# A change to a kernel

A Trainium2 kernel in raw Bass. Each change is traced through the code before it is run; then its result is given, and at the end why.

## The inputs

From the reference program:

~~~python
kernel_name = 'mk_hybrid_d1_jaxref_r8_3efc69'
~~~

The reference program's inputs, by name, type and shape:

~~~text
L0_attn_a_x: float32 [16, 256, 128]
L0_attn_a_Wq: float32 [128, 128]
L0_attn_a_bq: float32 [128]
L0_attn_a_Wk: float32 [128, 128]
L0_attn_a_bk: float32 [128]
L0_attn_a_Wv: float32 [128, 128]
L0_attn_a_bv: float32 [128]
L0_attn_a_Wo: float32 [128, 128]
L0_attn_a_bo: float32 [128]
L0_attn_a_nrope_freq: float32 [1]
L0_attn_b_attn_w: float32 [384, 128]
L0_attn_b_attn_b: float32 [384]
L0_attn_b_out_w: float32 [128, 128]
L0_attn_b_out_b: float32 [128]
L0_ffn_w1_w: float32 [512, 128]
L0_ffn_w1_s: float32 [512]
L0_ffn_w2_w: float32 [512, 128]
L0_ffn_w2_s: float32 [512]
L0_ffn_h1_w: float32 [512, 512]
L0_ffn_h1_s: float32 [512]
L0_ffn_h2_w: float32 [512, 512]
L0_ffn_h2_s: float32 [512]
L0_ffn_w3_w: float32 [128, 512]
L0_ffn_w3_s: float32 [128]
~~~

## The kernel

This version passes the check below. Parts that the changes do not touch are left out, as marked.

~~~python
from contextlib import ExitStack
import concourse.bass as bass
import numpy as np
from concourse import mybir
F32 = mybir.dt.float32
F32R = mybir.dt.float32r
BF16 = mybir.dt.bfloat16
I32 = mybir.dt.int32
ALU = mybir.AluOpType
ACT = mybir.ActivationFunctionType
AX = mybir.AxisListType
P = 128
B, T, E = 16, 256, 128
SEQS = 2
TOK = SEQS * T
TILES = TOK // P
BLOCKS = B * T // TOK
HID = 512
KC = HID // P
WCOLS = 2 * HID + 2 * KC * HID + KC * E
# ... lines 21 to 30 left out
SCALE_B = DB**-0.5
# ... lines 32 to 34 left out
for _name, _n in (("s1", KC), ("s2", KC), ("h1s", KC), ("h2s", KC), ("bq", 1), ("bqr", 1), ("bk", 1), ("bkr", 1),
# ... lines 36 to 39 left out
class Block:
    def __init__(self, pair, odd):
        self.pair, self.odd = pair, odd
        self.t = 2 * pair + odd
    def after(self, n):
        return Block(self.pair + (self.odd + n) // 2, (self.odd + n) % 2)
# ... lines 46 to 48 left out
def build(nc, io, layers=("A", "F", "B", "F")):
    ctx = ExitStack()
    with ctx:
        scope = [ctx]
        def sb(name, shape, dt=F32):
            return scope[-1].enter_context(nc.sbuf_tensor(name, shape, dt))
        def sem(name):
            return ctx.enter_context(nc.semaphore(name))
        banks = [ctx.enter_context(nc.psum_tensor(f"bank{i}", [P, 512], F32)) for i in range(5)]
        banks3 = ctx.enter_context(nc.psum_tensor("banks3", [P, 3, 512], F32))
# ... lines 59 to 69 left out
        xnT = [sb(f"xnT{i}", [P, TOK]) for i in range(2)]
        def col(name, i=0):
            at, _ = COLS[name]
            return cols[:, at + i:at + i + 1]
# ... lines 74 to 96 left out
        class Norm:
# ... lines 98 to 104 left out
            def dve(self, dve, b, first):
                t = b.t
                for s in range(TILES):
                    nc.vector.bn_stats(stats[:, s, :], X[:, bass.ds(TILES * t + s, 1), :]).then_inc(self.stats, 1)
                dve.drain()
                for s in range(TILES):
                    nc.vector.bn_aggr(mv[:, s, :], stats[:, s, :]).then_inc(self.moments, 1)
                dve.wait_ge(self.rstd, t + 1)
                if not first:
                    dve.wait_ge(self.read, t)
                for s in range(TILES):
                    nc.vector.tensor_scalar(xn[:, s, :], X[:, bass.ds(TILES * t + s, 1), :], mv[:, s, 0:1],
                                            rstd[:, s:s + 1], ALU.subtract, ALU.mult).then_inc(self.xn, 1)
            def pool(self, pool, b):
                t = b.t
                pool.wait_ge(self.moments, TILES * (t + 1))
                nc.gpsimd.tensor_tensor(veps[:, :], mv[:, :, 1], eps_t[:, :], ALU.add).then_inc(self.veps, 1)
                pool.wait_ge(self.veps, t + 1)
                pool.wait_ge(self.xn, TILES * t)
                nc.gpsimd.tensor_tensor(rstd[:, :], veps[:, :], mhalf[:, :], ALU.pow).then_inc(self.rstd, 1)
            def pe(self, pe, b, bank):
                pe.wait_ge(self.xn, TILES * (b.t + 1))
                for s in range(TILES):
                    last = nc.tensor.transpose(bank[:, s * P:(s + 1) * P], xn[:, s, :], ident[:, :])
                last.then_inc(self.read, 1)
# ... lines 130 to 142 left out
        def run_odd(engine, body):
            body(engine, Block(0, 0), False, True)
            with engine.Fori(0, BLOCKS // 2 - 1) as i:
                body(engine, Block(i, 1), True, True)
                body(engine, Block(i + 1, 0), True, True)
            body(engine, Block(BLOCKS // 2 - 1, 1), True, False)
        def attention_a(x_ready_before):
# ... lines 150 to 153 left out
            qT = [sb(f"a_qT{i}", [P, TOK]) for i in range(2)]
            kT = [sb(f"a_kT{i}", [P, TOK]) for i in range(2)]
            v = [sb(f"a_v{i}", [P, TILES, E]) for i in range(2)]
            turned = sb("a_turned", [P, TOK])
            straight = sb("a_straight", [P, TOK])
# ... lines 159 to 164 left out
            oT = sb("a_oT", [P, TOK])
# ... lines 166 to 173 left out
            norm = Norm("a")
# ... lines 175 to 201 left out
            s_done = sem("a_x_updated")
# ... lines 203 to 208 left out
            def pool_tables(pool):
# ... lines 210 to 212 left out
                nc.gpsimd.tensor_tensor(tcol[:, 3:4], tcol[:, 2:3], col("exponent"), ALU.pow).then_inc(s_tab, 1)
            def act_tables(act):
                act.wait_ge(s_in, 32)
                nc.scalar.activation(tcol[:, 0:1], col("freq"), ACT.Exp, scale=-1.0).then_inc(s_taba, 1)
# ... lines 217 to 219 left out
            def dve_tables(dve):
# ... lines 221 to 240 left out
                nc.vector.tensor_scalar(S[:, :], tab[0][:, :], col("sign"), 2.0, ALU.mult, ALU.mult).then_inc(s_tr, 1)
                nc.vector.tensor_scalar(tab[1][:, :], tab[3][:, :], col("spatial"), -2.0,
# ... lines 243 to 245 left out
            def pe_T(pe, n):
                pe.wait_ge(s_ro, 2 * n.t)
                norm.pe(pe, n, misc[0])
            def pe_proj(pe, n, which):
                t = n.t
                xT = xnT[n.odd][:, :]
# ... lines 252 to 266 left out
            def pe_scores(pe, b, n):
# ... lines 268 to 272 left out
                at = slice(64 * h, 64 * h + 64)
                for qt in range(2):
                    last = mm(score[n % 2][:, qt * T:(qt + 1) * T],
                              qT[b.odd][at, s * T + qt * P:s * T + (qt + 1) * P],
                              kT[b.odd][at, s * T:(s + 1) * T])
# ... lines 278 to 287 left out
            def pe_pv(pe, b, n):
# ... lines 289 to 293 left out
                for kc in range(2):
                    last = mm(o_bank[64 * h:64 * h + 64, s * T:(s + 1) * T],
                              v[b.odd][:, 2 * s + kc, 64 * h:64 * h + 64], probT[n % 2][:, kc, :],
                              start=kc == 0, stop=kc == 1)
                last.then_inc(s_pv, 1)
            def pe_out(pe, b):
                pe.wait_ge(s_oc, b.t + 1)
                pe.wait_ge(s_done, b.t)
                token_major(y_bank, oT, wA[:, WO, :]).then_inc(s_y, 1)
            def pe_body(pe, b, before, more):
                n = b.after(1)
# ... lines 305 to 307 left out
                if more:
# ... lines 309 to 312 left out
                if more:
                    pe_proj(pe, n, "q")
                pe_scores(pe, b, 3)
                if more:
# ... lines 317 to 319 left out
                if more:
# ... lines 321 to 323 left out
                if more:
                    pe_proj(pe, n, "kr")
                pe_pv(pe, b, 3)
                if more:
                    pe_proj(pe, n, "v")
                pe_out(pe, b)
            def pe_program(pe):
# ... lines 331 to 333 left out
                norm.pe(pe, first, misc[0])
                for which in ("q", "qr", "k", "kr", "v"):
                    pe_proj(pe, first, which)
                run_odd(pe, pe_body)
            def act_xT(act, n):
                act.wait_ge(norm.read, n.t + 1)
                nc.scalar.activation(xnT[n.odd][:, :], misc[0][:, :], ACT.Copy).then_inc(s_xT, 1)
            def act_exp(act, b, n):
# ... lines 342 to 344 left out
                for qt in range(2):
                    last = nc.scalar.activation(prob[n % 2][:, qt, :], score[n % 2][:, qt * T:(qt + 1) * T], ACT.Exp,
                                                bias=nm[n % 2][:, qt:qt + 1], scale=SCALE_A,
# ... lines 348 to 355 left out
            def act_body(act, b, before, more):
                act_exp(act, b, 0)
                act_exp(act, b, 1)
                act_probT(act, b, 0)
                if more:
                    act_xT(act, b.after(1))
                act_exp(act, b, 2)
                act_probT(act, b, 1)
                act_exp(act, b, 3)
                act_probT(act, b, 2)
                act_probT(act, b, 3)
            def act_program(act):
                act_xT(act, Block(0, 0))
                nc.scalar.preload_act_table(ACT.Exp)
                run_odd(act, act_body)
            def as_seqs(ap):
                return ap.rearrange("p (s t) -> p s t", s=SEQS)
            def dve_rope(dve, n, which):
                t = n.t
                k = which in ("k", "kr")
                if which in ("q", "k"):
                    dve.wait_ge(s_k if k else s_q, t + 1)
                    dve.wait_ge(s_ro, 2 * t + k)
                    nc.vector.scalar_tensor_tensor(
                        out=as_seqs(straight[:, :]), in0=as_seqs(misc[1][:, :]), scalar=col("bk" if k else "bq"),
                        in1=C[:, :].unsqueeze(1).to_broadcast([P, SEQS, T]), op0=ALU.add, op1=ALU.mult).then_inc(s_st, 1)
                else:
                    dve.wait_ge(s_kr if k else s_qr, t + 1)
                    nc.vector.scalar_tensor_tensor(
                        out=as_seqs(turned[:, :]), in0=as_seqs(misc[0][:, :]), scalar=col("bkr" if k else "bqr"),
                        in1=S[:, :].unsqueeze(1).to_broadcast([P, SEQS, T]), op0=ALU.add, op1=ALU.mult).then_inc(s_tu, 1)
            def dve_v(dve, n):
                dve.wait_ge(s_v, n.t + 1)
                nc.vector.tensor_tensor(v[n.odd][:, :, :], tiles_of(misc[1]), row4("bv"), ALU.add).then_inc(s_vr, 1)
# ... lines 390 to 403 left out
            def dve_body(dve, b, before, more):
                n = b.after(1)
                if more:
                    norm.dve(dve, n, False)
                dve_max(dve, b, 0)
                dve_max(dve, b, 1)
                dve_normalise(dve, b, 0)
                dve_max(dve, b, 2)
                dve_normalise(dve, b, 1)
                if more:
                    dve_rope(dve, n, "q")
                dve_max(dve, b, 3)
                dve_normalise(dve, b, 2)
                if more:
                    dve_rope(dve, n, "qr")
                    dve_rope(dve, n, "k")
                dve_normalise(dve, b, 3)
                if more:
                    dve_rope(dve, n, "kr")
                dve.wait_ge(s_pv, UNITS * (b.t + 1))
                dve.wait_ge(s_y, b.t)
                nc.vector.tensor_copy(oT[:, :], o_bank[:, :]).then_inc(s_oc, 1)
                if more:
                    dve_v(dve, n)
                dve.wait_ge(s_y, b.t + 1)
                dve.wait_ge(s_bo, b.t + 1)
                nc.vector.tensor_tensor(xblk(b.t), tiles_of(y_bank), xblk(b.t), ALU.add).then_inc(s_done, 1)
            def dve_program(dve):
                first = Block(0, 0)
                dve.wait_ge(s_x0, 16)
                norm.dve(dve, first, True)
# ... lines 435 to 439 left out
                run_odd(dve, dve_body)
            def pool_rope(pool, n):
                t = n.t
                for k, (out, have) in enumerate(((qT, 1), (kT, 2))):
                    pool.wait_ge(s_st, 2 * t + have)
                    pool.wait_ge(s_tu, 2 * t + have)
                    nc.gpsimd.tensor_tensor(out[n.odd][:, :], straight[:, :], turned[:, :], ALU.add).then_inc(s_ro, 1)
            def pool_body(pool, b, before, more):
                if more:
                    norm.pool(pool, b.after(1))
                nc.gpsimd.tensor_tensor(xblk(b.t), xblk(b.t), row4("bo"), ALU.add).then_inc(s_bo, 1)
                if more:
                    pool_rope(pool, b.after(1))
            def pool_program(pool):
                first = Block(0, 0)
                norm.pool(pool, first)
                pool_rope(pool, first)
                run_odd(pool, pool_body)
            return Stage(done=s_done, sp=[sp_program], act=[act_tables, act_program],
                                   dve=[dve_tables, dve_program], pool=[pool_tables, pool_program], pe=[pe_program])
        ffn = {}
        def ffn_weights():
# ... lines 462 to 465 left out
            s_w = [sem(f"f_weights_loaded{i}") for i in range(2)]
            s_hi = sem("f_weights_hi")
            s_lo = sem("f_weights_lo")
            sc = sb("f_scales", [P, 2, KC])
            s_sc = sem("f_scales_ready")
            n = WCOLS // piece
            some = sb("f_lo_in_piece", [P, WCOLS // piece])
            some_row = sb("f_lo_in_row", [P, 1])
            ones = sb("f_ones", [P, 1])
            flag = sb("f_lo_anywhere", [1, 1], I32)
            s_sm = sem("f_lo_counted")
            s_cnt = sem("f_lo_summed")
            s_all = sem("f_lo_total")
            s_flag = sem("f_lo_flag_ready")
            def sp_split(sp):
                for i in range(n):
                    if i >= 2:
                        sp.wait_ge(s_sm, i - 1)
                    sp.dma_start(stage[:, i % 2, :], io["wF"][:, i * piece:(i + 1) * piece]).then_inc(s_w[i % 2], 16)
            def pool_split(pool):
                for i in range(n):
                    at = slice(i * piece, (i + 1) * piece)
                    pool.wait_ge(s_hi, i + 1)
                    nc.gpsimd.tensor_tensor(wlo[:, at], stage[:, i % 2, :], whi[:, at].bitcast(F32),
                                            ALU.subtract).then_inc(s_lo, 1)
            def act_split(act):
                for i in range(n):
                    act.wait_ge(s_w[i % 2], 16 * (i // 2 + 1))
                    nc.scalar.activation(whi[:, i * piece:(i + 1) * piece], stage[:, i % 2, :],
                                         ACT.Copy).then_inc(s_hi, 1)
            def dve_split(dve):
                dve.wait_ge(s_in, 32)
                s1, s2 = COLS["s1"][0], COLS["s2"][0]
                nc.vector.tensor_scalar_mul(sc[:, 0, :], cols[:, s1:s1 + KC], 0.5).then_inc(s_sc, 1)
                dve.wait_ge(s_sc, 1)
                nc.vector.tensor_tensor(sc[:, 1, :], sc[:, 0, :], cols[:, s2:s2 + KC], ALU.mult).then_inc(s_sc, 1)
                for i in range(n):
                    dve.wait_ge(s_lo, i + 1)
                    nc.vector.tensor_scalar(stage[:, i % 2, :], wlo[:, i * piece:(i + 1) * piece].bitcast(F32), 0.0, None,
                                            ALU.not_equal, ALU.add, accum_out=some[:, i:i + 1]).then_inc(s_sm, 1)
                nc.vector.memset(ones[:, :], 1.0).then_inc(s_sc, 1)
                dve.wait_ge(s_sm, n)
                nc.vector.reduce_sum(some_row[:, :], some[:, :], AX.X).then_inc(s_cnt, 1)
                dve.wait_ge(s_all, 1)
                nc.vector.tensor_copy(flag[:, :], banks[0][0:1, 0:1]).then_inc(s_flag, 1)
            def pe_split(pe):
                pe.wait_ge(s_cnt, 1)
                pe.wait_ge(s_sc, 3)
                mm(banks[0][0:1, 0:1], some_row[:, :], ones[:, :]).then_inc(s_all, 1)
            ffn.update(flag=flag, s_flag=s_flag, whi=whi, wlo=wlo, s_lo=s_lo, n=n, sc=sc, s_sc=s_sc)
            at = 0
            for name, k, m in (("w1", 1, HID), ("w2", 1, HID), ("h1", KC, HID), ("h2", KC, HID), ("w3", KC, E)):
                ffn[name] = [w[:, at:at + k * m].rearrange("p (k m) -> p k m", k=k) for w in (whi, wlo)]
                at += k * m
            return Stage(sp=[sp_split], act=[act_split], dve=[dve_split], pool=[pool_split], pe=[pe_split])
# ... lines 521 to 527 stand in the diff
            ffn["u"] = [sb(f"{F}_gate{i}", [P, TOK]) for i in range(2)]
            ffn["hf"] = [sb(f"{F}_hidden{i}", [P, TOK]) for i in range(2)]
            ffn["gf"] = [sb(f"{F}_gelu{i}", [P, TOK]) for i in range(2)]
            ffn["y"] = sb(f"{F}_y", [P, TILES, E])
            norm = Norm(F)
            xhi, xlo = ffn["xn"]
            hhi, hlo = ffn["h"]
            g1hi, g1lo = ffn["g1"]
            g2hi, g2lo = ffn["g2"]
            th, uu, hf, gf, y, sc = (ffn[k] for k in ("th", "u", "hf", "gf", "y", "sc"))
            t_bank = banks[0]
            a_bank, b_bank = banks[1:3], banks[3:5]
            z_bank = [banks3[:, 0, :], banks3[:, 1, :]]
            y_bank = banks3[:, 2, :]
            s_xhi = sem(f"{F}_xn_hi")
            s_xlo = sem(f"{F}_xn_lo")
            s_ab = sem(f"{F}_gate_products")
            s_th = sem(f"{F}_tanh")
            s_u = sem(f"{F}_gate")
            s_hf = [sem(f"{F}_hidden{i}") for i in range(2)]
            s_hhi = sem(f"{F}_hidden_hi")
            s_hlo = [sem(f"{F}_hidden_lo{i}") for i in range(2)]
            s_z = sem(f"{F}_products")
            s_gf = sem(f"{F}_gelu")
            s_ghi = [sem(f"{F}_gelu_hi{i}") for i in range(2)]
            s_glo = [sem(f"{F}_gelu_lo{i}") for i in range(2)]
            s_y = sem(f"{F}_projected")
            s_ys = sem(f"{F}_scaled")
            s_done = sem(f"{F}_x_updated")
            GENERAL = ((0, 0), (0, 1), (1, 0))
            WHOLE = ((0, 0), (0, 1))
            def product(out, w, x, kcs, sl, parts):
                terms = [(w[i][:, kc, sl], x[j][kc]) for kc in range(kcs) for i, j in parts]
# ... lines 561 to 591 stand in the diff
                    pe.wait_ge(s_glo[slot], 4 * t + 4)
                for s in range(TILES):
                    terms = [((g2hi, g2lo)[j][:, kc, s * P:(s + 1) * P], ffn["w3"][i][:, kc, :]) for kc in range(KC)
                             for i, j in parts]
                    for n, (l, r) in enumerate(terms):
# ... lines 597 to 612 stand in the diff
                if x_before is not None:
                    pe.wait_ge(x_before, BLOCKS)
                pe.wait_ge(ffn["s_lo"], ffn["n"])
                pe.wait_ge(ffn["s_flag"], 1)
                norm.pe(pe, Block(0, 0), t_bank)
                with pe.If(pe.value_load(ffn["flag"][0:1, 0:1], min_val=0, max_val=P * WCOLS) > 0):
                    pe_blocks(pe, GENERAL)
                with pe.Else():
                    pe_blocks(pe, WHOLE)
# ... lines 622 to 656 stand in the diff
                                        ALU.subtract).then_inc(s_xlo, 1)
            def dve_gates(dve, n):
                t = n.t
                for c in range(KC):
                    slot = c % 2
                    dve.wait_ge(s_th, KC * t + c + 1)
                    nc.vector.scalar_tensor_tensor(out=uu[slot][:, :], in0=th[slot][:, :], scalar=1.0,
                                                   in1=a_bank[slot][:, :], op0=ALU.add, op1=ALU.mult).then_inc(s_u, 1)
                    dve.wait_ge(s_u, KC * t + c + 1)
                    dve.wait_ge(s_hlo[slot], 2 * t + c // 2)
# ... lines 667 to 687 stand in the diff
                else:
                    dve.wait_ge(s_x0, 16)
                    dve.wait_ge(s_x1, 16)
                norm.dve(dve, Block(0, 0), True)
# ... lines 692 to 724 stand in the diff
            wB = sb("wB", [P, 4, E])
            WQ, WK, WV, WO = range(4)
            REP = 2 * DB
            ident_b = sb("b_ident", [P, P], BF16)
            mask = sb("b_mask", [P, GROUPS, P], BF16)
            qs = [sb(f"b_queries{i}", [P, GROUPS, TOK], F32R) for i in range(2)]
            kz = [sb(f"b_keys{i}", [P, HB, TOK], F32R) for i in range(2)]
            va = [sb(f"b_values{i}", [P, TILES, HB, REP]) for i in range(2)]
            split = {k: sb(f"b_{k}", [P, TOK], F32R) for k in ("q_hi", "q_lo", "k_hi", "k_lo")}
            prob = [sb(f"b_prob{i}", [P, 3, P]) for i in range(2 * GROUPS)]
            seg = sb("b_segment_max", [P, GROUPS, SEQS, 3 * GROUPS])
            mx = sb("b_max", [P, TILES, GROUPS, GROUPS])
            nmT = sb("b_negative_max", [HB, TOK], F32R)
            o_sb = sb("b_o", [P, GROUPS, TOK])
            oT = sb("b_oT", [P, TOK])
            den = sb("b_den", [P, TOK])
            constant_rows = (oT[0:DB, :], den[0:DB, :])
            inv = sb("b_inv", [P, TOK])
            oTn = sb("b_oTn", [P, TOK])
            SLOTS = QUART // DB
            q_dram = [nc.dram_tensor(f"b_q_dram{i}", (HB, SLOTS, DB, TOK), F32) for i in range(2)]
            k_dram = [nc.dram_tensor(f"b_k_dram{i}", (HB, SLOTS, DB, TOK), F32) for i in range(2)]
            o_dram = nc.dram_tensor("b_o_dram", (GROUPS, P, TOK), F32)
            first_pass = banks3
            second_pass = banks[0:2]
            o_bank = banks[2:4]
            misc = banks[4]
            norm = Norm("b")
            s_w = sem("b_weights_loaded")
            s_c = sem("b_constants_ready")
            s_cp = sem("b_masks_ready")
            s_i = sem("b_constant_rows_stored")
            s_xT = sem("b_xnT_ready")
            s_q, s_k, s_v = sem("b_q_product"), sem("b_k_product"), sem("b_v_product")
            s_hi, s_lo, s_vr = sem("b_hi_ready"), sem("b_lo_ready"), sem("b_v_ready")
            s_st = [sem(f"b_rows_stored{i}") for i in range(2)]
            s_ld = [[sem(f"b_rows_loaded{g}_{i}") for i in range(2)] for g in range(GROUPS)]
            s_p1 = sem("b_first_scores")
            s_red = sem("b_segments_reduced")
            s_mx = sem("b_max_ready")
            s_mt = sem("b_max_transposed")
            s_nm = sem("b_negative_max_ready")
            s_ml = [sem(f"b_max_rows_loaded{i}") for i in range(2)]
            s_p2 = sem("b_second_scores")
            s_ex = sem("b_exponentials")
            s_ms = sem("b_masked")
            s_turn = sem("b_mask_turn")
            s_pv = [sem(f"b_values_weighted{i}") for i in range(2)]
            s_oc = [sem(f"b_output_copied{i}") for i in range(2)]
            s_os = sem("b_output_stored")
            s_ol = sem("b_output_loaded")
            s_inv = sem("b_inverse_denominator")
            s_on = sem("b_output_normalised")
            s_y = sem("b_projected")
            s_bo = sem("b_bias_added_to_x")
            s_done = sem("b_x_updated")
# ... lines 781 to 786 left out
            def pe_T(pe, n):
                wait(pe, s_nm, n.t - 1)
                norm.pe(pe, n, misc)
            def pe_q(pe, n):
                pe.wait_ge(s_xT, n.t + 1)
                project(misc, wB[:, WQ, :], xnT[n.odd][:, :]).then_inc(s_q, 1)
            def pe_k(pe, n):
                pe.wait_ge(s_lo, 2 * n.t + 1)
                project(misc, wB[:, WK, :], xnT[n.odd][:, :]).then_inc(s_k, 1)
            def pe_v(pe, n, ks):
                pe.wait_ge(s_lo, ks)
                token_major(misc, xnT[n.odd], wB[:, WV, :]).then_inc(s_v, 1)
# ... lines 799 to 801 left out
            def pe_first(pe, m, n):
                g, s = group(n)
                if s == 0:
                    pe.wait_ge(s_ld[g][m.odd], LOADS * (m.pair + 1))
                pe.wait_ge(s_red, STEPS * m.t + n)
                at = s * T
                q, k = qs[m.odd], kz[m.odd][:, g * GROUPS:(g + 1) * GROUPS, :]
# ... lines 809 to 821 left out
            def pe_second(pe, b, n, j):
                g, s = group(n)
                u = GROUPS * n + j
                slot = j % 2
                wait(pe, s_ex, UNITS * b.t + u - 1)
                at = s * T
                k, q = kz[b.odd][:, g * GROUPS + j, :], qs[b.odd][:, g, :]
                mm(second_pass[slot][:, 0:T], k[:, at:at + P], q[:, at:at + T])
                mm(second_pass[slot][:, T:T + P], k[:, at + P:at + T], q[:, at + P:at + T]).then_inc(s_p2, 1)
            def pe_values(pe, b, n):
# ... lines 832 to 836 left out
                for kc in range(2):
                    for j in range(GROUPS):
                        pr = prob[GROUPS * (n % 2) + j]
                        last = mm(o_bank[n % 2][QUART * j:QUART * j + REP, kc * P:T],
                                  va[b.odd][:, 2 * s + kc, g * GROUPS + j, :],
                                  pr[:, 2:3, :] if kc else pr[:, 0:2, :], start=kc == 0, stop=kc == 1)
                last.then_inc(s_pv[n % 2], 1)
            def pe_body(pe, b, before, one, two):
                n1, n2 = b.after(1), b.after(2)
                for n in range(STEPS):
                    if n == 0:
                        pe.wait_ge(s_ml[b.odd], 16 * GROUPS * (b.pair + 1))
                    pe_second(pe, b, n, 0)
                    pe_second(pe, b, n, 1)
                    if one and (n, 0) in P1_AT:
                        pe_first(pe, n1, P1_AT[n, 0])
                    pe_second(pe, b, n, 2)
                    pe_second(pe, b, n, 3)
                    if one and (n, 1) in P1_AT:
                        pe_first(pe, n1, P1_AT[n, 1])
                    if n:
                        pe_values(pe, b, n - 1)
                    if two and n == 0:
                        pe_T(pe, n2)
                    if two and n == 1:
                        pe_q(pe, n2)
                    if two and n == 2:
                        pe_k(pe, n2)
                    if one and n == 3:
                        pe_v(pe, n1, 2 * (b.t + 3) if two else 2 * (b.t + 2))
                    if before and n == 4:
                        if one:
                            pe.wait_ge(s_vr, b.t + 2)
                        pe_out(pe, b.after(-1))
                    if one and n == 6:
                        if before:
                            pe.wait_ge(s_done, b.t)
                        else:
                            pe.wait_ge(s_vr, b.t + 2)
                        pe_maxT(pe, n1)
                pe_values(pe, b, STEPS - 1)
            def pe_program(pe):
# ... lines 879 to 885 left out
                for n in (b0, b1):
                    if n is b1:
                        pe.wait_ge(s_lo, 2)
                    norm.pe(pe, n, misc)
# ... lines 890 to 896 left out
                run_two(pe, pe_body)
                pe_out(pe, Block(BLOCKS // 2 - 1, 1))
            def act_xT(act, n):
                act.wait_ge(norm.read, n.t + 1)
                nc.scalar.activation(xnT[n.odd][:, :], misc[:, :], ACT.Copy).then_inc(s_xT, 1)
            def act_hi(act, n, k):
                act.wait_ge(s_k if k else s_q, n.t + 1)
                wait(act, s_st[1 - n.odd], 96 * (n.pair + n.odd))
                nc.scalar.activation(split["k_hi" if k else "q_hi"][:, :], misc[:, :], ACT.Identity,
                                     bias=col("bk_b" if k else "bq_b")).then_inc(s_hi, 1)
            def act_exp(act, b, n, j):
# ... lines 908 to 911 left out
                nc.scalar.activation(prob[u % (2 * GROUPS)][:, :, :],
                                     second_pass[j % 2][:, 0:3 * P].rearrange("p (c q) -> p c q", c=3), ACT.Exp,
                                     scale=SCALE_B).then_inc(s_ex, 1)
# ... lines 915 to 921 left out
            def act_max(act, m):
                act.wait_ge(s_mt, m.t + 1)
                wait(act, s_ml[1 - m.odd], 16 * GROUPS * (m.pair + m.odd))
                nc.scalar.activation(nmT[:, :], misc[0:HB, :], ACT.Copy, scale=-1.0).then_inc(s_nm, 1)
                act.wait_ge(s_nm, m.t + 1)
                act.wait_ge(s_p1, STEPS * (m.t + 1))
                for j in range(GROUPS):
                    row = QUART * j + 3 * DB
                    act.dma_start(qs[m.odd][row:row + 1, :, :].bitcast(F32),
                                  nmT[GROUPS * j:GROUPS * (j + 1), :].bitcast(F32))\
                        .then_inc(s_ml[m.odd], 16)
            def act_body(act, b, before, one, two):
                n1, n2 = b.after(1), b.after(2)
                for n in range(STEPS):
                    for j in range(GROUPS):
                        act_exp(act, b, n, j)
                    if n:
                        act_out(act, b, n - 1)
                    if two and n == 0:
                        act_xT(act, n2)
                    if two and n == 1:
                        act_hi(act, n2, 0)
                    if two and n == 2:
                        act_hi(act, n2, 1)
                    if one and n == 6:
                        act_max(act, n1)
                act_out(act, b, STEPS - 1)
            def act_program(act):
# ... lines 950 to 955 left out
                run_two(act, act_body)
            def dve_lo(dve, n, k):
                dve.wait_ge(s_hi, 2 * n.t + k + 1)
                hi, lo = (split[("k_" if k else "q_") + part] for part in ("hi", "lo"))
                nc.vector.scalar_tensor_tensor(out=lo[:, :], in0=misc[:, :], scalar=col("bk_b" if k else "bq_b"),
                                               in1=hi[:, :].bitcast(F32), op0=ALU.add,
                                               op1=ALU.subtract).then_inc(s_lo, 1)
            def dve_v(dve, n):
                dve.wait_ge(s_v, n.t + 1)
                nc.vector.tensor_tensor(
                    va[n.odd][:, :, :, 0:DB], misc[:, :].rearrange("p (s h d) -> p s h d", s=TILES, h=HB),
# ... lines 967 to 988 left out
            def dve_down(dve, b):
                dve.wait_ge(s_y, b.t + 1)
                dve.wait_ge(s_bo, b.t + 1)
                nc.vector.tensor_tensor(xblk(b.t), tiles_of(misc), xblk(b.t), ALU.add).then_inc(s_done, 1)
            def dve_body(dve, b, before, one, two):
                n1, n2 = b.after(1), b.after(2)
                if two:
                    norm.dve(dve, n2, False)
                for n in range(STEPS):
                    if one and (n, 0) in P1_AT:
                        dve_first(dve, n1, P1_AT[n, 0])
                    if one and (n, 1) in P1_AT:
                        dve_first(dve, n1, P1_AT[n, 1])
                    if two and n == 1:
                        dve_lo(dve, n2, 0)
                    if two and n == 2:
                        dve_lo(dve, n2, 1)
                    if one and n == 3:
                        dve_v(dve, n1)
                    if before and n == 3:
                        dve_out(dve, b.after(-1))
                    if before and n == 4:
                        dve_down(dve, b.after(-1))
                if one:
                    dve_max(dve, n1)
            def dve_program(dve):
# ... lines 1015 to 1030 left out
                for n in (Block(0, 0), Block(0, 1)):
                    norm.dve(dve, n, n.t == 0)
# ... lines 1033 to 1038 left out
                run_two(dve, dve_body)
# ... lines 1040 to 1049 left out
            def pool_body(pool, b, before, one, two):
                if two:
                    norm.pool(pool, b.after(2))
                if before:
                    nc.gpsimd.tensor_tensor(xblk(b.t - 1), xblk(b.t - 1), row4("bo_b"), ALU.add).then_inc(s_bo, 1)
                for n in range(STEPS):
                    pool_mask(pool, b, n)
            def pool_program(pool):
# ... lines 1058 to 1066 left out
                norm.pool(pool, Block(0, 0))
                norm.pool(pool, Block(0, 1))
                run_two(pool, pool_body)
# ... lines 1070 to 1077 left out
            def sp_rows(sp, n, v, fresh):
                if not fresh:
                    for g in range(GROUPS):
                        sp.wait_ge(s_ld[g][n.odd], v["loaded"])
                for name, dram, parts in (("q", q_dram, ("hi", "lo", "hi")), ("k", k_dram, ("hi", "hi", "lo"))):
                    sp.wait_ge(s_lo, v[f"{name}_lo"])
                    for c, part in enumerate(parts):
                        sp.dma_start(dram[n.odd].ap()[:, c, :, :], split[f"{name}_{part}"][:, :].bitcast(F32))\
                            .then_inc(s_st[n.odd], 16)
                sp.wait_ge(s_st[n.odd], v["stored"])
                for g in range(GROUPS):
                    if not fresh:
                        sp.wait_ge(s_p2, v["used"][g])
                    heads = slice(g * GROUPS, (g + 1) * GROUPS)
                    sp.dma_start(qs[n.odd][:, g, :].bitcast(F32),
                                 q_dram[n.odd].ap()[heads].rearrange("j c d t -> (j c d) t")).then_inc(s_ld[g][n.odd], 16)
                    for j in range(GROUPS):
                        sp.dma_start(kz[n.odd][QUART * j:QUART * (j + 1), g * GROUPS + j, :].bitcast(F32),
                                     k_dram[n.odd].ap()[g * GROUPS + j].rearrange("c d t -> (c d) t"))\
                            .then_inc(s_ld[g][n.odd], 16)
# ... lines 1098 to 1100 left out
            def sp_out(sp, b, v):
                for slot in range(2):
                    sp.wait_ge(s_oc[slot], v["copied"])
# ... lines 1104 to 1109 left out
            def sp_body(sp, b, before, one, two):
                out_at = out_values(sp, b.after(-1)) if before else None
                rows_at = rows_values(sp, b.after(2)) if two else None
                if before:
                    sp_out(sp, b.after(-1), out_at)
                if two:
                    sp_rows(sp, b.after(2), rows_at, False)
            def sp_program(sp):
# ... lines 1118 to 1128 left out
                run_two(sp, sp_body)
                last = Block(BLOCKS // 2 - 1, 1)
                sp_out(sp, last, out_values(sp, last))
            return Stage(done=s_done, sp=[sp_program], act=[act_program], dve=[dve_program],
                                   pool=[pool_program], pe=[pe_program])
        def run_two(engine, body):
            last = BLOCKS // 2 - 1
            body(engine, Block(0, 0), False, True, True)
            with engine.Fori(0, last - 1) as i:
                body(engine, Block(i, 1), True, True, True)
                body(engine, Block(i + 1, 0), True, True, True)
            body(engine, Block(last - 1, 1), True, True, True)
            body(engine, Block(last, 0), True, True, False)
            body(engine, Block(last, 1), True, False, False)
        def sp_load_rest(sp):
            sp.dma_start(X[:, TILES:, :], x_dram[:, TILES:, :]).then_inc(s_x1, 16)
        def sp_store(sp):
            for t in range(BLOCKS):
                sp.wait_ge(done, t + 1)
                at = slice(TILES * t, TILES * (t + 1))
# ... lines 1149 to 1152 left out
        for k, kind in enumerate(layers):
            if kind == "F" and split not in stages:
# ... lines 1155 to 1191 left out
def host_layout(d):
# ... lines 1193 to 1205 left out
    per = lambda v: v.reshape(KC, P).T
# ... lines 1207 to 1229 left out
~~~

## The check

Each version is built for the chip and then run in the instruction-level simulator with its race detector on. The run must end, and the outputs must be finite and agree with the reference within bounds. A version can fail by a data race, a semaphore race, a deadlock, NaN or inf, wrong values, a read of memory that it has not written, or a refusal by the build. The simulator fills memory that was never written with NaN and refuses most reads of bytes that still belong to an earlier tile. The race detector takes semaphore waits and drains, with what follows from them, as order. Queue order serves between TensorE's matmuls and transposes, except in the row-tile case below; on another engine it does not order a compute instruction's write after an earlier compute instruction's read, whatever the distance. It also counts as data races, when nothing orders them, two engines on one PSUM bank and 32-partition quadrant, reads included; two matmuls from different row tiles of one tiling mode into one bank and quadrant; and two Pool instructions in which different Q7 cores both read or both write the same 16 partitions, the cores being counted from each operand's start partition. A wait on an engine's compute instruction covers its earlier compute instructions. Most reads of SBUF or PSUM bytes last written under another tensor's name are refused, padding included.

## Change 1, to the kernel above

~~~diff
--- before.py
+++ after.py
@@ -521,7 +521,7 @@
         def feed_forward(layer, x_before):
             F = layer
             ffn["xn"] = [[sb(f"{F}_xn_{part}{i}", [P, TOK], F32R) for i in range(2)] for part in ("hi", "lo")]
-            ffn["h"] = [sb(f"{F}_h_{part}", [P, KC, TOK], F32R) for part in ("hi", "lo")]
+            ffn["h"] = [[sb(f"{F}_h_{part}{i}", [P, KC, TOK], F32R) for i in range(2)] for part in ("hi", "lo")]
             ffn["g1"] = [sb(f"{F}_g1_{part}", [P, KC, TOK], F32R) for part in ("hi", "lo")]
             ffn["g2"] = [sb(f"{F}_g2_{part}", [P, KC, TOK], F32R) for part in ("hi", "lo")]
             ffn["th"] = [sb(f"{F}_tanh{i}", [P, TOK]) for i in range(2)]
@@ -561,31 +561,31 @@
                 for n, (l, r) in enumerate(terms):
                     last = mm(out, l, r, start=n == 0, stop=n == len(terms) - 1)
                 return last
-            def pe_gates(pe, n, parts):
+            def pe_gate(pe, n, c, parts):
                 t = n.t
-                pe.wait_ge(s_xlo, t + 1)
-                pe.wait_ge(s_xhi, t + 1)
+                if c == 0:
+                    pe.wait_ge(s_xlo, t + 1)
+                    pe.wait_ge(s_xhi, t + 1)
                 x = [[xhi[n.odd][:, :]], [xlo[n.odd][:, :]]]
-                for c in range(KC):
-                    if c >= 2:
-                        pe.wait_ge(s_hf[c % 2], 2 * t + c // 2)
-                    sl = slice(c * P, (c + 1) * P)
-                    product(a_bank[c % 2][:, :], ffn["w1"], x, 1, sl, parts)
-                    product(b_bank[c % 2][:, :], ffn["w2"], x, 1, sl, parts).then_inc(s_ab, 1)
-            def pe_hidden(pe, b, second, parts, middle=None):
+                if c >= 2:
+                    pe.wait_ge(s_hf[c % 2], 2 * t + c // 2)
+                sl = slice(c * P, (c + 1) * P)
+                product(a_bank[c % 2][:, :], ffn["w1"], x, 1, sl, parts)
+                product(b_bank[c % 2][:, :], ffn["w2"], x, 1, sl, parts).then_inc(s_ab, 1)
+            def pe_hidden(pe, b, second, parts, beside=None):
                 t = b.t
-                x = (g1hi, g1lo) if second else (hhi, hlo)
+                x = (g1hi, g1lo) if second else (hhi[b.odd], hlo[b.odd])
                 w = ffn["h2" if second else "h1"]
                 ready = s_glo if second else s_hlo
                 for slot in range(2):
                     pe.wait_ge(ready[slot], 4 * t + 2 if second else 2 * t + 2)
                 x = [[x[j][:, kc, :] for kc in range(KC)] for j in range(2)]
                 for c in range(KC):
-                    if c == 2 and middle:
-                        middle()
                     pe.wait_ge(s_ghi[c % 2], 4 * t + 2 * second + c // 2)
                     product(z_bank[c % 2], w, x, KC, slice(c * P, (c + 1) * P), parts)\
                         .then_inc(s_z, 1)
+                    if beside:
+                        beside(c)
             def pe_down(pe, b, parts):
                 t = b.t
                 for slot in range(2):
@@ -597,16 +597,16 @@
                         last = mm(y_bank[:, s * P:(s + 1) * P], l, r, start=n == 0, stop=n == len(terms) - 1)
                 last.then_inc(s_y, 1)
             def pe_blocks(pe, parts):
-                def body(pe, b, before, more):
-                    n = b.after(1)
-                    pe_hidden(pe, b, False, parts, (lambda: norm.pe(pe, n, t_bank)) if more else None)
+                def body(pe, b, before, one, two):
+                    n1, n2 = b.after(1), b.after(2)
+                    pe_hidden(pe, b, False, parts, (lambda c: pe_gate(pe, n1, c, parts)) if one else None)
                     if before:
                         pe_down(pe, b.after(-1), parts)
-                    if more:
-                        pe_gates(pe, n, parts)
-                    pe_hidden(pe, b, True, parts)
-                pe_gates(pe, Block(0, 0), parts)
-                run_odd(pe, body)
+                    pe_hidden(pe, b, True, parts, (lambda c: norm.pe(pe, n2, t_bank) if c == 2 else None) if two else None)
+                for c in range(KC):
+                    pe_gate(pe, Block(0, 0), c, parts)
+                norm.pe(pe, Block(0, 1), t_bank)
+                run_two(pe, body)
                 pe.wait_ge(s_ys, BLOCKS - 1)
                 pe_down(pe, Block(BLOCKS // 2 - 1, 1), parts)
             def pe_program(pe):
@@ -622,35 +622,36 @@
             def act_xhi(act, n):
                 act.wait_ge(norm.read, n.t + 1)
                 nc.scalar.activation(xhi[n.odd][:, :], t_bank[:, :], ACT.Copy).then_inc(s_xhi, 1)
-            def act_tanh(act, n):
+            def act_tanh(act, n, c):
+                act.wait_ge(s_ab, KC * n.t + c + 1)
+                act.wait_ge(s_hf[c % 2], 2 * n.t + c // 2)
+                nc.scalar.activation(th[c % 2][:, :], a_bank[c % 2][:, :], ACT.Tanh,
+                                     scale=sc[:, 0, c:c + 1]).then_inc(s_th, 1)
+            def act_gelu(act, b, second, c):
+                hi = g2hi if second else g1hi
+                act.wait_ge(s_z, 2 * KC * b.t + KC * second + c + 1)
+                act.wait_ge(s_glo[c % 2], 4 * b.t + 2 * second + c // 2)
+                scale = col("h2s" if second else "h1s", c)
+                nc.scalar.activation(gf[c % 2][:, :], z_bank[c % 2], ACT.Gelu, scale=scale).then_inc(s_gf, 1)
+                nc.scalar.activation(hi[:, c, :], z_bank[c % 2], ACT.Gelu, scale=scale).then_inc(s_ghi[c % 2], 1)
+            def act_body(act, b, before, one, two):
+                n1, n2 = b.after(1), b.after(2)
                 for c in range(KC):
-                    act.wait_ge(s_ab, KC * n.t + c + 1)
-                    act.wait_ge(s_hf[c % 2], 2 * n.t + c // 2)
-                    nc.scalar.activation(th[c % 2][:, :], a_bank[c % 2][:, :], ACT.Tanh,
-                                         scale=sc[:, 0, c:c + 1]).then_inc(s_th, 1)
-            def act_gelu(act, b, second, middle=None):
-                hi = g2hi if second else g1hi
+                    act_gelu(act, b, False, c)
+                    if one:
+                        act_tanh(act, n1, c)
                 for c in range(KC):
-                    if c == 2 and middle:
-                        middle()
-                    act.wait_ge(s_z, 2 * KC * b.t + KC * second + c + 1)
-                    act.wait_ge(s_glo[c % 2], 4 * b.t + 2 * second + c // 2)
-                    scale = col("h2s" if second else "h1s", c)
-                    nc.scalar.activation(gf[c % 2][:, :], z_bank[c % 2], ACT.Gelu, scale=scale).then_inc(s_gf, 1)
-                    nc.scalar.activation(hi[:, c, :], z_bank[c % 2], ACT.Gelu, scale=scale).then_inc(s_ghi[c % 2], 1)
-            def act_body(act, b, before, more):
-                n = b.after(1)
-                act_gelu(act, b, False)
-                if more:
-                    act_xhi(act, n)
-                    act_tanh(act, n)
-                act_gelu(act, b, True)
+                    act_gelu(act, b, True, c)
+                    if two and c == 2:
+                        act_xhi(act, n2)
             def act_program(act):
                 act_xhi(act, Block(0, 0))
                 act.wait_ge(ffn["s_sc"], 2)
                 nc.scalar.preload_act_table(ACT.Gelu)
-                act_tanh(act, Block(0, 0))
-                run_odd(act, act_body)
+                for c in range(KC):
+                    act_tanh(act, Block(0, 0), c)
+                act_xhi(act, Block(0, 1))
+                run_two(act, act_body)
             def dve_xlo(dve, n):
                 dve.wait_ge(s_xhi, n.t + 1)
                 nc.vector.tensor_tensor(xlo[n.odd][:, :], t_bank[:, :], xhi[n.odd][:, :].bitcast(F32),
@@ -667,21 +668,21 @@
                     nc.vector.scalar_tensor_tensor(out=hf[slot][:, :], in0=b_bank[slot][:, :], scalar=sc[:, 1, c:c + 1],
                                                    in1=uu[slot][:, :], op0=ALU.mult, op1=ALU.mult).then_inc(s_hf[slot], 1)
                     dve.wait_ge(s_hf[slot], 2 * t + c // 2 + 1)
-                    nc.vector.tensor_copy(hhi[:, c, :], hf[slot][:, :]).then_inc(s_hhi, 1)
+                    nc.vector.tensor_copy(hhi[n.odd][:, c, :], hf[slot][:, :]).then_inc(s_hhi, 1)
             def dve_down(dve, b):
                 dve.wait_ge(s_y, b.t + 1)
                 nc.vector.tensor_tensor(y[:, :, :], tiles_of(y_bank), row4("w3s"), ALU.mult).then_inc(s_ys, 1)
                 dve.wait_ge(s_ys, b.t + 1)
                 nc.vector.tensor_tensor(xblk(b.t), y[:, :, :], xblk(b.t), ALU.add).then_inc(s_done, 1)
-            def dve_body(dve, b, before, more):
-                n = b.after(1)
-                if more:
-                    norm.dve(dve, n, False)
-                    dve_xlo(dve, n)
+            def dve_body(dve, b, before, one, two):
+                n1, n2 = b.after(1), b.after(2)
+                if one:
+                    dve_gates(dve, n1)
                 if before:
                     dve_down(dve, b.after(-1))
-                if more:
-                    dve_gates(dve, n)
+                if two:
+                    norm.dve(dve, n2, False)
+                    dve_xlo(dve, n2)
             def dve_program(dve):
                 if x_before is not None:
                     dve.wait_ge(x_before, BLOCKS)
@@ -692,33 +693,36 @@
                 dve_xlo(dve, Block(0, 0))
                 dve.wait_ge(s_in, 32)
                 dve_gates(dve, Block(0, 0))
-                run_odd(dve, dve_body)
+                norm.dve(dve, Block(0, 1), False)
+                dve_xlo(dve, Block(0, 1))
+                run_two(dve, dve_body)
                 dve.wait_ge(s_done, BLOCKS - 1)
                 dve_down(dve, Block(BLOCKS // 2 - 1, 1))
-            def pool_hlo(pool, n):
+            def pool_hlo(pool, n, c):
+                pool.wait_ge(s_hhi, KC * n.t + c + 1)
+                nc.gpsimd.tensor_tensor(hlo[n.odd][:, c, :], hf[c % 2][:, :], hhi[n.odd][:, c, :].bitcast(F32),
+                                        ALU.subtract).then_inc(s_hlo[c % 2], 1)
+            def pool_glo(pool, b, second, c):
+                hi, lo = (g2hi, g2lo) if second else (g1hi, g1lo)
+                pool.wait_ge(s_gf, 2 * KC * b.t + KC * second + c + 1)
+                pool.wait_ge(s_ghi[c % 2], 4 * b.t + 2 * second + c // 2 + 1)
+                nc.gpsimd.tensor_tensor(lo[:, c, :], gf[c % 2][:, :], hi[:, c, :].bitcast(F32),
+                                        ALU.subtract).then_inc(s_glo[c % 2], 1)
+            def pool_body(pool, b, before, one, two):
                 for c in range(KC):
-                    pool.wait_ge(s_hhi, KC * n.t + c + 1)
-                    nc.gpsimd.tensor_tensor(hlo[:, c, :], hf[c % 2][:, :], hhi[:, c, :].bitcast(F32),
-                                            ALU.subtract).then_inc(s_hlo[c % 2], 1)
-            def pool_glo(pool, b, second):
-                hi, lo = (g2hi, g2lo) if second else (g1hi, g1lo)
+                    pool_glo(pool, b, False, c)
+                    if one:
+                        pool_hlo(pool, b.after(1), c)
                 for c in range(KC):
-                    pool.wait_ge(s_gf, 2 * KC * b.t + KC * second + c + 1)
-                    pool.wait_ge(s_ghi[c % 2], 4 * b.t + 2 * second + c // 2 + 1)
-                    nc.gpsimd.tensor_tensor(lo[:, c, :], gf[c % 2][:, :], hi[:, c, :].bitcast(F32),
-                                            ALU.subtract).then_inc(s_glo[c % 2], 1)
-            def pool_body(pool, b, before, more):
-                n = b.after(1)
-                if more:
-                    norm.pool(pool, n)
-                pool_glo(pool, b, False)
-                if more:
-                    pool_hlo(pool, n)
-                pool_glo(pool, b, True)
+                    if two and c == 1:
+                        norm.pool(pool, b.after(2))
+                    pool_glo(pool, b, True, c)
             def pool_program(pool):
                 norm.pool(pool, Block(0, 0))
-                pool_hlo(pool, Block(0, 0))
-                run_odd(pool, pool_body)
+                for c in range(KC):
+                    pool_hlo(pool, Block(0, 0), c)
+                norm.pool(pool, Block(0, 1))
+                run_two(pool, pool_body)
             return Stage(done=s_done, sp=[], act=[act_program], dve=[dve_program], pool=[pool_program],
                                    pe=[pe_program])
         def attention_b(x_before):
~~~

### Trace

1. The diff, hunk by hunk.
 - `ffn["h"]`: hi and lo each become two [P, KC, TOK] F32R buffers, picked by block parity.
 - `pe_gates` becomes `pe_gate(pe, n, c, parts)`; `pe_hidden` takes `beside(c)`, called after each product. Banks 1 to 4 and `z_bank`.
 - `pe_blocks`: gates of n1 sit inside the first hidden pass, the transpose of n2 inside the second; the loop is `run_two`. `t_bank`, `y_bank`.
 - ACT: tanh(n1, c) beside gelu(b, first, c); `act_xhi(n2)` after second gelu c == 2.
 - DVE: `dve_body` order is now gates(n1), down(b-1), norm(n2), xlo(n2).
 - Pool: `pool_hlo` and `pool_glo` per chunk, interleaved; norm(n2) before second glo c == 1.

2. Constants: `TOK` = 512, `BLOCKS` = 8, `KC` = 4. `run_two` has last = 3: bodies t = 0, then t = 1..4 in the Fori (i = 0, 1), then t = 5 (all flags), t = 6 (`two` False), t = 7 (`one` and `two` False). Each block gets its gates once (0 in the prologue, 1..7 in bodies 0..6) and its norm once (0 and 1 before, 2..7 in bodies 0..5).

3. Space: two more buffers of 4*512*4 = 8192 bytes per partition, 16 KiB in all. Among the tensors alive in the layer: whi and wlo 45056, X 16384, h 32768, g1 and g2 32768, xn pairs 8192, th/u/hf/gf 16384, y 2048, xnT 4096, or 157696 bytes. The remaining tensors are partly left out, so the total cannot be formed; nothing printed shows the limit reached.

4. Are the doubled h buffers safe? DVE writes `hhi[n.odd][:, c, :]` for n1 after `dve.wait_ge(s_th, KC * t + c + 1)`. That tanh waited on `s_ab` of gate(n1, c), which PE issues after hidden(b-1, first), the last reader of that parity. The semaphore rides on a matmul, and the Trainium skill (TensorE) states matmuls complete in program order. `hlo` is written by Pool after `s_hhi`, hence later still. Closed.

5. Are the gate banks free? gate(n1, 0) and gate(n1, 1) have no `s_hf` wait. hidden(b, first) waits first for `s_hlo[slot]` >= 2t+2, which covers all four hf of block b, the last readers of `b_bank`, and the reads of `a_bank` that hf follows through `s_u`. For c = 2, 3 the wait `s_hf[c % 2]` >= 2(t+1)+1 covers chunks 0 and 1 of n1. In the prologue, c = 2 waits `s_hf[0]` >= 1. Closed.

6. `t_bank` and the xn pairs: norm.pe(n2) overwrites `t_bank` in the second hidden pass. gate(n1, 0) waited `s_xlo` >= n1.t+1 and `s_xhi` >= n1.t+1, so both readers are done. For norm.pe(Block(0, 1)), gate(0, 0) waited `s_xlo` >= 1. `xhi[n2.odd]` was last read by gate(b), in front of the transpose whose `read` ACT waits on; xlo follows `s_xhi`. Closed.

7. The norm buffers: norm.dve(n2) has a drain before `bn_aggr` overwrites `mv`, and its earlier rstd wait orders the old stats read. `veps` is rewritten only after the new moments, which DVE issues after the previous rstd wait. `xn` waits `self.read` >= n2.t. Closed.

8. z, gf and g buffers: z_bank[c % 2] reuse waits `s_ghi` 4t + 2*second + c//2; gf and hi reuse waits the matching `s_glo`. g1 is rewritten after `s_z` of hidden(b, first), behind hidden(b-1, second) on PE; g2 after `s_z` of hidden(b, second), behind pe_down(b-1). Closed.

9. Can the engines lock? Body 0: PE product z0, gate(1, 0) needs xlo(1), which is issued before the loop on DVE with ACT `act_xhi(Block(0, 1))` ready. ACT gelu(0) then tanh(1, 0); DVE gates(1, 0); Pool glo(0), hlo(1, 0). PE gate(1, 2) needs `s_hf[0]` >= 3, given by DVE chunk 0. Second half in body 1: DVE down(0) needs pe_down(0), which follows hidden(1, first) and needs `s_glo` >= 4, from body 0. Then DVE gives moments(3), Pool's norm proceeds after glo(second, 0), and gelu(second, 2) needs `s_glo[0]` >= 4t+3, that same glo. No cycle.

10. `y_bank`: `pe_down` waits only `pe.wait_ge(s_glo[slot], 4 * t + 4)`. The reader is DVE's `nc.vector.tensor_tensor(y[:, :, :], tiles_of(y_bank), row4("w3s"), ALU.mult).then_inc(s_ys, 1)`. What orders pe_down(b-1) behind dve_down(b-2)? Before the change, dve_down(b-2) preceded gates(b) on DVE, and hidden(b) waited `s_hlo` of block b, so it was covered. Now gates(b) comes first in DVE body b-1, with down(b-2) behind it, so `s_hlo` no longer covers the read.

11. Middle trip, b = 4: gate(5, 0) in hidden(4, first) waits `s_xlo` >= 6. xlo(5) is the tail of DVE body 3, behind down(2). pe_down(3) follows, so it is ordered. b = 6: gate(7, 0) waits `s_xlo` >= 8, from DVE body 5, behind down(4); pe_down(5) is ordered. These trips close through the `one` branch.

12. Last trip, b = 7: `one` is False, so no gate and no `s_xlo` wait. DVE body 6 is gates(7), down(5), and nothing more. PE body 7 waits `s_hlo[slot]` >= 16 (from gates(7) via Pool, in front of down(5)), then `s_ghi` 28, 28, 29, 29 (ACT). Those ACT gelus wait on PE and Pool; Pool's glo waits on ACT. pe_down(6) waits `s_glo[slot]` >= 28, Pool again. None of these chains contains down(5). So the matmul of pe_down(6) writes `banks3[:, 2, :]` with nothing ordering it after down(5)'s read of that bank. The `pe.wait_ge(s_ys, BLOCKS - 1)` stands only before pe_down(7), after the write in question.

13. The same place on `y` in SBUF: down(6) in DVE body 7 writes `y` after waiting `s_y` >= 7. The add of down(5), incrementing `s_done` to 6, read `y`. In earlier bodies the drain of norm.dve(n2) lies between two downs; body 6 has `two` False and no norm. The `s_y` wait reaches pe_down(6), which is not behind down(5). The write after read on DVE is also unordered. For down(7), `s_done` >= 7 covers it.

14. Weighing: the dependency graph has no deadlock, and data indices agree with block numbers. At the tail, pe_down(6) against dve_down(5) on `y_bank`, and then down(6) against down(5) on `y`, have no ordering path, whichever If branch is taken. In time the old read probably finishes long before, so values would likely be right, but the detector counts only waits and drains. The forecast is a data race first on the `y_bank` PSUM bank in the last trip of the first F layer.

Verdict before the run: it fails with a data race (chance of passing: 5 in 100).

### Result

The version failed with a data race.

~~~text
PsumBankConflict: PSUM bank conflict (core 0): PE WRITE(banks3) and the earlier DVE READ(banks3) both use PSUM bank 7, partitions 0-31, and nothing orders them: the earlier instruction is DVE instruction #548 and engine PE is only synchronized with DVE instructions through #547.
Prior Instruction I-3077 : DVE TensorTensor wait:S[f1_projected]>=6 out=[dt.float32@f1_y_set:[[512, 128], [1, 512]]] in=[dt.float32@banks3_set+1024:[[1536, 128], [1, 512]], dt.float32@rows_set+256:[[640, 128], [0, 4], [1, 128]]] op=AluOpType.mult  update:S[f1_scaled]++1
Current Instruction I-7916 :  PE Matmult wait:S[f1_gelu_lo1]>=28 out=[dt.float32@banks3_set+1024:[[1536, 128], [1, 128]]] in=[dt.float32r@whi_set+5120:[[5632, 128], [1, 128]], dt.float32r@f1_g2_hi_set:[[2048, 128], [1, 128]]] start_tensor_calc=True stop_tensor_calc=False tile_size=(128, 128) tile_position=(0, 0) 
~~~

## Trying a fix

Step 12 found this fault. DVE #548, waiting `f1_projected` >= 6, is down(5); the PE matmul, waiting `f1_gelu_lo1` >= 28, opens pe_down(6). Offset 1024 is `banks3[:, 2, :]`, bank 7. Step 13 names the companion slip on `y`, mended here too.

~~~diff
--- before.py
+++ after.py
@@ -591,4 +591,5 @@
                 for slot in range(2):
                     pe.wait_ge(s_glo[slot], 4 * t + 4)
+                pe.wait_ge(s_ys, t)
                 for s in range(TILES):
                     terms = [((g2hi, g2lo)[j][:, kc, s * P:(s + 1) * P], ffn["w3"][i][:, kc, :]) for kc in range(KC)
@@ -672,4 +673,5 @@
             def dve_down(dve, b):
                 dve.wait_ge(s_y, b.t + 1)
+                dve.wait_ge(s_done, b.t)
                 nc.vector.tensor_tensor(y[:, :, :], tiles_of(y_bank), row4("w3s"), ALU.mult).then_inc(s_ys, 1)
                 dve.wait_ge(s_ys, b.t + 1)
~~~

With `s_ys` >= t, pe_down(6) follows the `y_bank` read of down(5). With `s_done` >= 6, down(6) rewrites `y` only after the add of down(5) has read it. Neither wait closes a cycle: down(b-2) needs pe_down(b-2) and gates(b), whose PE work precedes pe_down(b-1). Later increments follow the waits, and no buffer is added. The remaining risk is a second fault that the first one hid, perhaps in left-out lines; a pass is likely. Chance of passing: 90 in 100.

The patched version passed the check.

The pass confirms the patched program under the check; it was not run on a chip. The patch cures the fault: the last trips gain the missing order. In the other trips the two waits repeat order that `s_xlo` and the norm's drain already give, so no overlap of the change is lost. No run tested the `s_done` hunk alone, so its need rests on the code.

## Why change 1 failed

The rule is from the code and the check: `pe_down` must not overwrite `y_bank` until a wait covers DVE's read of it. Before the change, down(b-2) stood ahead of gates(b) on DVE, so `s_hlo` covered it.

The Trainium skill says the chip does not arbitrate a bank collision. A whole hidden pass on PE follows gates(7), so an actual overlap looks unlikely.

The trace in hindsight. Step 12 decided it: body 7 has no gate, so nothing orders pe_down(6) behind down(5). Its 16 (2\*7+2), 28 (4\*7) and 28 (4\*6+4) recount correctly. Step 10 rightly shows that `s_hlo` no longer covers the read, and step 11 that `s_xlo` covers it in the trips that still have a gate.

Step 13's second fault, down(6) writing `y` over down(5)'s read, follows from the code, but no run reported it. The patched version mends it as well.

Step 3's 157696 bytes recounts correctly, but its space question rested on left-out tensors; that the build got through settles it. The first run ended at the race and left step 9 open. The patched version ran to the end, and since it only adds waits, which cannot remove a deadlock, step 9 holds. Step 14's remark that values would likely be right without the order stays unsettled.

To carry over. When the order of an engine's work changes, an increment that used to follow a read may come to stand ahead of it, and a wait on that increment no longer covers the read. Recheck each write-after-read of a bank or buffer in every body, the peeled ones included: a flag may remove there the wait or drain that covers it in the other trips.
